# A change to a kernel

A Trainium2 kernel in raw Bass. Each change is traced through the code before it is run; then its result is given, and at the end why.

## The inputs

The reference program's inputs, by name, type and shape:

~~~text
x: float32 [4, 512, 512]
cond_2048: float32 [4, 512]
fside_BxSx1_0: float32 [4, 512, 1]
L0_cond_ada_w: float32 [512, 3072]
L0_cond_ada_b: float32 [3072]
L0_cond_qkv_w: float32 [512, 6144]
L0_cond_qkv_b: float32 [6144]
L0_cond_out_w: float32 [2048, 512]
L0_cond_out_b: float32 [512]
L0_cond_ffn_w1: float32 [512, 2048]
L0_cond_ffn_b1: float32 [2048]
L0_cond_ffn_w2: float32 [2048, 512]
L0_cond_ffn_b2: float32 [512]
L1_cond_b: float32 [512]
L2_cond_coupling: float32 [512, 512]
L2_cond_bias: float32 [512]
~~~

## The kernel

This version passes the check below. Parts that the changes do not touch are left out, as marked.

~~~python
import concourse.bass as bass
from concourse import mybir
from contextlib import ExitStack
F32 = mybir.dt.float32
I32 = mybir.dt.int32
BF16 = mybir.dt.bfloat16
F32R = mybir.dt.float32r
ACT = mybir.ActivationFunctionType
ALU = mybir.AluOpType
AX = mybir.AxisListType
P = 128
B, T, D = 4, 512, 512
TC, DC = T // P, D // P
NTILE = B * TC
HEADS, DH = 16, 128
INNER = HEADS * DH
MLP = 2048
MC = MLP // P
QSCALE = DH ** -0.5
LN_EPS = 1e-6
# ... lines 21 to 27 stand in the diff
        self.nc, self.ends = nc, {}
        def sb(name, shape, dt=F32):
            tensor = ctx.enter_context(nc.sbuf_tensor(name, shape, dt))
            self.ends[name] = nc.sbuf_base
            return tensor
        self.tok = sb("tok", [P, NTILE, D])
        self.acc = sb("acc", [P, NTILE, D])
        self.feat = sb("feat", [P, DC, B, T])
        self.gate = sb("gate", [P, 2, B, D])
        self.work = sb("work", [P, 22400])
        self.ident = sb("ident", [P, P])
        self.sel = sb("sel", [B, B, P])
        self.condT = sb("condT", [P, DC, B])
        self.adaT = sb("adaT", [P, 4, DC, B])
        self.out_b = sb("out_b", [P, D])
        self.b2 = sb("b2", [P, D])
        self.vecT = sb("vecT", [P, VECS])
        self.b1T = self.vecT[:, 0:MC]
        self.emb_s = self.vecT[:, MC:MC + NTILE]
        self.convbT = self.vecT[:, 32:32 + DC]
        self.cbiasT = self.vecT[:, 36:36 + DC]
        self.qkv_bT = self.vecT[:, 40:40 + 3 * HEADS].rearrange("p (t h) -> p t h", t=3)
        self.stats = sb("stats", [P, NTILE, 6])
        self.mv = sb("mv", [P, NTILE, 2])
        self.rstd = sb("rstd", [P, 2, NTILE])
        self.small = sb("small", [P, 64])
        self.psum = [ctx.enter_context(nc.psum_tensor(f"bank{i}", [P, 512], F32)) for i in range(8)]
        self.const_ready = ctx.enter_context(nc.semaphore("const_ready"))
        self.vec_loaded = ctx.enter_context(nc.semaphore("vec_loaded"))
        self.vecT_ready = ctx.enter_context(nc.semaphore("vecT_ready"))
        self.x_reloaded = [ctx.enter_context(nc.semaphore(f"x_reloaded{b}")) for b in range(B)]
        self.w1_loaded = ctx.enter_context(nc.semaphore("w1_loaded"))
        self.coupling_loaded = ctx.enter_context(nc.semaphore("coupling_loaded"))
    def rounded(self, name, within, start, shape):
        n = 1
        for k in within.shape[1:]:
            n *= k
        first = self.ends[within.name] - 4 * (n - start)
        return self.nc.alloc_sbuf_tensor_at(name, [P] + shape, F32R, offset=first)
    def cut(self, start, shape):
        n = 1
        for s in shape:
            n *= s
        flat = self.work[:, start:start + n]
        if len(shape) == 1:
            return flat
        names = "abc"[:len(shape)]
        return flat.rearrange(f"p ({' '.join(names)}) -> p {' '.join(names)}",
                              **{k: v for k, v in zip(names, shape)})
def layernorm_engines(nc, ctx, mem, block_name, src, shift, norm, cond_ready):
    def sem(name):
        return ctx.enter_context(nc.semaphore(f"{block_name}_{name}"))
    stat, var_ready, std_ready, norm_ready, turned, act_out, dve_out = (
        sem(n) for n in ("stat", "var_ready", "std_ready", "norm_ready", "turned", "act_out", "dve_out"))
    bank = mem.psum[4:8]
    def dve(e, src_ready):
        for b in range(B):
# ... lines 85 to 92 left out
            e.tensor_scalar(mem.rstd[:, 0, b * TC:(b + 1) * TC], mem.mv[:, b * TC:(b + 1) * TC, 1],
                            LN_EPS, None, ALU.add).then_inc(var_ready, 1)
# ... lines 95 to 100 left out
            for n, t in enumerate(tiles):
                e.tensor_scalar(norm[:, b % 2, n], src[:, t], mem.mv[:, t, 0:1],
                                mem.rstd[:, 1, t:t + 1], ALU.subtract, ALU.mult).then_inc(norm_ready, 1)
            cond_ready(e)
            for c in (1, 3):
                e.wait_ge(turned, DC * b + c + 1)
                e.tensor_scalar(mem.feat[:, c, b], bank[c][:, :], mem.adaT[:, shift + 1, c, b:b + 1],
                                mem.adaT[:, shift, c, b:b + 1], ALU.mult, ALU.add).then_inc(dve_out, 1)
    def act(e):
        for b in range(B):
# ... lines 111 to 114 left out
            for c in (0, 2):
                e.wait_ge(turned, DC * b + c + 1)
                e.activation(mem.feat[:, c, b], bank[c][:, :], ACT.Identity,
                             bias=mem.adaT[:, shift, c, b:b + 1],
                             scale=mem.adaT[:, shift + 1, c, b:b + 1]).then_inc(act_out, 1)
    def pe(e):
        for b in range(B):
            e.wait_ge(norm_ready, TC * (b + 1))
            for c in range(DC):
                if b >= 1:
                    e.wait_ge(act_out if c % 2 == 0 else dve_out, 2 * (b - 1) + c // 2 + 1)
                for n in range(TC):
                    last = e.transpose(bank[c][:, n * P:(n + 1) * P], norm[:, b % 2, n, c * P:(c + 1) * P],
                                       mem.ident[:, :])
                last.then_inc(turned, 1)
    return dve, act, pe, turned, act_out, dve_out
def prepare(nc, mem, a):
# ... lines 132 to 135 left out
    ada_b, cond = rows[:, 0:6 * D], rows[:, 6 * D:7 * D]
    vec_rows = mem.cut(19456, [P])[0:VECS]
    with ExitStack() as ctx:
        def sem(name):
            return ctx.enter_context(nc.semaphore(name))
        x_loaded = [sem(f"x_loaded{b}") for b in range(B)]
        w_loaded = [sem(f"ada_w_loaded{n}") for n in range(6)]
        cond_loaded, adab_loaded, zeroed = sem("cond_loaded"), sem("adab_loaded"), sem("zeroed")
        rows_loaded, rows_turned = sem("rows_loaded"), sem("rows_turned")
        cond_turned, condT_ready = sem("cond_turned"), sem("condT_ready")
        ada_done, ada_ready, ada_turned, adaT_ready = (sem(n) for n in ("ada_done", "ada_ready", "ada_turned", "adaT_ready"))
        gate_done, gate_ready = sem("gate_done"), sem("gate_ready")
        turned_bank, bank = mem.psum[2], mem.psum
# ... lines 149 to 154 left out
        def _(e):
            e.dma_start(cond, a["cond"]).then_inc(cond_loaded, 16)
            e.dma_start(ada_b, a["ada_b"].rearrange("(o n) -> o n", o=1).broadcast_to((B, 6 * D))).then_inc(adab_loaded, 16)
            at = 0
            for name in ("ffn_b1", "fside", "conv_b", "bias", "qkv_b"):
# ... lines 160 to 170 left out
        def _(e):
# ... lines 172 to 174 left out
            e.affine_select(out=mem.ident[:, :], in_=mem.ident[:, :], compare_op=ALU.not_equal, fill=1.0,
                            base=0, pattern=[[-1, P]], channel_multiplier=1).then_inc(mem.const_ready, 1)
            e.affine_select(out=mem.sel[:, :, :], in_=mem.sel[:, :, :], compare_op=ALU.not_equal, fill=1.0,
                            base=0, pattern=[[-1, B], [0, P]], channel_multiplier=1).then_inc(mem.const_ready, 1)
        @block.scalar
        def _(e):
# ... lines 181 to 184 left out
            for k in range(2):
                for b in range(B):
                    e.wait_ge(gate_done, k * B + b + 1)
                    e.activation(mem.gate[:, k, b], bank[b % 2][:, :], ACT.Copy).then_inc(gate_ready, 1)
        @block.tensor
        def _(e):
            e.wait_ge(mem.const_ready, 2)
            e.wait_ge(cond_loaded, 16)
            for c in range(DC):
                last = e.transpose(turned_bank[:, c * B:(c + 1) * B], cond[:, c * P:(c + 1) * P], mem.ident[0:B, 0:B])
            last.then_inc(cond_turned, 1)
            e.wait_ge(rows_loaded, 80)
            e.transpose(bank[3][:, 256:256 + VECS], vec_rows, mem.ident[0:VECS, 0:VECS]).then_inc(rows_turned, 1)
            e.wait_ge(condT_ready, 1)
            for n in range(6):
# ... lines 200 to 202 left out
                for c in range(DC):
                    last = e.matmul(bank[n % 2][0:B, :], mem.condT[:, c], ada_w[:, c, n * D:(n + 1) * D],
                                    start=(c == 0), stop=(c == DC - 1))
                last.then_inc(ada_done, 1)
            e.wait_ge(ada_ready, 6)
            for i, part in enumerate(PARTS):
                for c in range(DC):
                    at = part * D + c * P
                    last = e.transpose(bank[3][:, (i * DC + c) * B:(i * DC + c + 1) * B], ada[:, at:at + P],
                                       mem.ident[0:B, 0:B])
            last.then_inc(ada_turned, 1)
            ln_pe(e)
            for k, part in enumerate((2, 5)):
                for b in range(B):
                    if k * B + b >= 2:
                        e.wait_ge(gate_ready, k * B + b - 1)
                    e.matmul(bank[b % 2][:, :], mem.sel[:, b, :], ada[:, part * D:(part + 1) * D],
                             start=True, stop=True).then_inc(gate_done, 1)
        @block.vector
        def _(e):
# ... lines 223 to 225 left out
            e.tensor_copy(mem.vecT[:, :], bank[3][:, 256:256 + VECS]).then_inc(mem.vecT_ready, 1)
            e.wait_ge(adab_loaded, 16)
            for n in range(6):
                e.wait_ge(ada_done, n + 1)
                e.tensor_tensor(ada[:, n * D:(n + 1) * D], bank[n % 2][0:B, :], ada_b[:, n * D:(n + 1) * D],
                                ALU.add).then_inc(ada_ready, 1)
            e.wait_ge(ada_turned, 1)
            for i in range(4):
                part = bank[3][:, i * DC * B:(i + 1) * DC * B]
                e.tensor_scalar(mem.adaT[:, i].rearrange("p c b -> p (c b)"), part, float(i % 2), None,
                                ALU.add).then_inc(adaT_ready, 1)
            ln_dve(e, lambda e, b: e.wait_ge(x_loaded[b], 16))
def attention(nc, mem, a):
# ... lines 239 to 252 left out
    q, k = parts("q", T), parts("k", T)
    v_raw = place(T)
    v = parts("v", TC * DH)
    probs = place(TC, T)
    probsT = parts("probsT", TC, T)
    oT = parts("oT", T)
# ... lines 259 to 268 left out
    feat_hi = mem.rounded("feat_hi", mem.tok, 0, [DC, B, T])
    feat_lo = mem.rounded("feat_lo", mem.feat, 0, [DC, B, T])
# ... lines 271 to 275 left out
    with ExitStack() as ctx:
        def sem(name):
            return ctx.enter_context(nc.semaphore(name))
        w_loaded = [sem(f"head_loaded{i}") for i in range(2)]
        scale_set, w_scaled, w_rounded = sem("scale_set"), sem("w_scaled"), sem("w_rounded")
        w_split = [sem(f"head_split{i}") for i in range(2)]
        feat_rounded, x_reloaded = sem("feat_rounded"), mem.x_reloaded
        feat_split = [sem(f"feat_split{b}") for b in range(B)]
        acc_done, bias_scaled, bias_ready = sem("acc_done"), sem("bias_scaled"), sem("bias_ready")
        qkv_done, qk_hi, qkv_ready = sem("qkv_done"), sem("qk_hi"), sem("qkv_ready")
        score_done, max_ready, exp_ready, inv_ready = (
            sem(n) for n in ("score_done", "max_ready", "exp_ready", "inv_ready"))
        v_turned, v_hi, v_ready, p_turned, pT_hi, pT_ready = (
            sem(n) for n in ("v_turned", "v_hi", "v_ready", "p_turned", "pT_hi", "pT_ready"))
        o_done, oT_hi, oT_ready, proj_done = sem("o_done"), sem("oT_hi"), sem("oT_ready"), sem("proj_done")
        bank_qkv, bank_s, bank_o = mem.psum[0:2], mem.psum[2:4], mem.psum[6:8]
        turned_bank = [mem.psum[5], mem.psum[4]] + bank_s
# ... lines 293 to 319 left out
        def _(e):
            def split(i, count, g):
                e.wait_ge(w_loaded[i], 64 * (g + 1))
                wq = w_raw[i].rearrange("p (k t d) -> p k t d", k=DC, t=3)[:, :, 0]
                e.tensor_tensor(wq, wq, scale, ALU.mult).then_inc(w_scaled, 1)
                e.wait_ge(w_scaled, count + 1)
                e.tensor_tensor(w_hi[i][:, :], w_raw[i], ones, ALU.mult).then_inc(w_rounded, 1)
                e.tensor_tensor(ow_hi[i][:, :], ow_raw[i], ones[:, 0:D], ALU.mult).then_inc(w_rounded, 1)
                e.wait_ge(w_rounded, 2 * count + 2)
                e.tensor_tensor(w_lo[i][:, :], w_raw[i], w_hi[i][:, :], ALU.subtract).then_inc(w_split[i], 1)
                e.tensor_tensor(ow_lo[i][:, :], ow_raw[i], ow_hi[i][:, :], ALU.subtract).then_inc(w_split[i], 1)
# ... lines 331 to 334 left out
            for b in (2, 3):
                e.wait_ge(feat_rounded, b + 1)
                e.tensor_tensor(feat_lo[:, :, b], mem.feat[:, :, b], feat_hi[:, :, b], ALU.subtract).then_inc(feat_split[b], 1)
# ... lines 338 to 345 left out
        def pe_qkv(e, g, u, first):
# ... lines 347 to 349 left out
            if first and u < B:
                e.wait_ge(feat_split[b], 1)
            for t in range(3):
                m = n + t
                if not (first and m < 2):
                    e.wait_ge(qkv_ready, 3 * UNITS * g + m - 1)
                for c in range(DC):
                    last = pe_three(e, bank_qkv[m % 2][:, :], (chunk(w_hi[i], c, t), chunk(w_lo[i], c, t)),
                                    (feat_hi[:, c, b], feat_lo[:, c, b]), c == 0, c == DC - 1)
                last.then_inc(qkv_done, 1)
        def pe_project(e, g, u, t, first):
            i, U, m = (u // B) % 2, UNITS * g + u, 5 * u + 1 + t
            if t == 0:
                e.wait_ge(oT_ready, U + 1)
                if not first:
                    e.wait_ge(acc_done, TC * U)
            elif t >= 2:
                e.wait_ge(acc_done, TC * U + t - 1)
            tile = slice(t * P, (t + 1) * P)
            pe_three(e, bank_o[m % 2][:, :], (oT[0][:, tile], oT[1][:, tile]), (ow_hi[i][:, :], ow_lo[i][:, :]),
                     True, True).then_inc(proj_done, 1)
        def pe_pair(e, g, first=False, final=False):
            for u in range(UNITS):
                start = first and u == 0
                U = UNITS * g + u
                if start:
                    pe_qkv(e, g, 0, first)
                e.wait_ge(qkv_ready, 3 * U + 2)
                for t in range(TC):
                    if not (start and t < 2):
                        e.wait_ge(exp_ready, TC * U + t - 1)
                    tile = slice(t * P, (t + 1) * P)
                    pe_three(e, bank_s[t % 2][:, :], (q[0][:, tile], q[1][:, tile]), (k[0][:, :], k[1][:, :]), True, True).then_inc(score_done, 1)
                    if t == 1:
# ... lines 384 to 386 left out
                        for s in range(TC):
                            last = e.transpose(turned_bank[1][:, s * P:(s + 1) * P], v_raw[:, s * P:(s + 1) * P], mem.ident[:, :])
                        last.then_inc(v_turned, 1)
                    if t % 2 == 1 and not start:
                        for n in (t - 1, t):
                            pe_project(e, g, u - 1, n, first and u == 1)
                if not (final and u == UNITS - 1):
                    pe_qkv(e, g, u + 1, first)
                e.wait_ge(exp_ready, TC * U + TC)
                for s in range(TC):
                    if s == 1:
                        e.wait_ge(v_ready, U + 1)
                    for t in range(TC):
                        last = e.transpose(turned_bank[s][:, t * P:(t + 1) * P], probs[:, t, s * P:(s + 1) * P],
                                           mem.ident[:, :])
                    last.then_inc(p_turned, 1)
                if not start:
                    e.wait_ge(acc_done, TC * U - 1)
                for s in range(TC):
                    e.wait_ge(pT_ready, TC * U + s + 1)
                    keys = slice(s * DH, (s + 1) * DH)
                    last = pe_three(e, bank_o[(5 * u) % 2][:, :], (v[0][:, keys], v[1][:, keys]),
                                    (probsT[0][:, s], probsT[1][:, s]), s == 0, s == TC - 1)
                last.then_inc(o_done, 1)
# ... lines 411 to 414 left out
        def _(e):
            pe_pair(e, 0, first=True)
# ... lines 417 to 419 left out
        def act_qkv(e, g, u):
# ... lines 421 to 423 left out
            for t in range(2):
                e.wait_ge(qkv_done, 3 * U + t + 1)
                e.activation((q, k)[t][0][:, :], bank_qkv[(3 * u + t) % 2][:, :], ACT.Identity,
                             bias=pair_bias[:, t, i:i + 1]).then_inc(qk_hi, 1)
            e.wait_ge(qkv_done, 3 * U + 3)
            e.wait_ge(qkv_ready, 3 * U + 2)
            e.activation(v_raw, bank_qkv[(3 * u + 2) % 2][:, :], ACT.Identity,
                         bias=pair_bias[:, 2, i:i + 1]).then_inc(qkv_ready, 1)
        def act_pair(e, g, first=False, final=False):
            for u in range(UNITS):
                U = UNITS * g + u
                start = first and u == 0
                if start:
                    act_qkv(e, g, 0)
                for t in range(TC):
                    e.wait_ge(max_ready, TC * U + t + 1)
                    if t == 0 and not start:
                        e.wait_ge(p_turned, TC * U)
                        if not (first and u == 1):
                            e.wait_ge(inv_ready, U - 1)
                    e.activation(probs[:, t], bank_s[t % 2][:, :], ACT.Exp, bias=nmax[:, t:t + 1],
# ... lines 445 to 459 left out
        def _(e):
# ... lines 461 to 463 left out
            act_pair(e, 0, first=True)
# ... lines 465 to 467 left out
        def dve_rest(e, out, bank, hi):
            return e.tensor_tensor(out, bank[:, :], hi, ALU.subtract)
        def dve_qk(e, g, u):
            i, U = (u // B) % 2, UNITS * g + u
            for t in range(2):
                e.wait_ge(qk_hi, 2 * U + t + 1)
                hi, lo = (q, k)[t]
                e.scalar_tensor_tensor(out=lo[:, :], in0=bank_qkv[(3 * u + t) % 2][:, :], scalar=pair_bias[:, t, i:i + 1],
                                       in1=hi[:, :], op0=ALU.add, op1=ALU.subtract).then_inc(qkv_ready, 1)
                if t == 0:
                    e.wait_ge(qkv_ready, 3 * U + 1)
        def dve_bias(e, i, head):
            e.tensor_scalar(pair_bias[:, :, i:i + 1], mem.qkv_bT[:, :, bass.ds(head, 1)], 0.0, None, ALU.add).then_inc(bias_ready, 1)
        def dve_project(e, g, u, tiles, first):
            b, U = u % B, UNITS * g + u
            for t in tiles:
                e.wait_ge(proj_done, TC * U + t + 1)
                tile = mem.acc[:, b * TC + t]
                e.scalar_tensor_tensor(out=tile, in0=bank_o[(5 * u + 1 + t) % 2][:, :], scalar=rinv[:, t:t + 1],
                                       in1=mem.out_b[:, :] if first and u < B else tile,
                                       op0=ALU.mult, op1=ALU.add).then_inc(acc_done, 1)
        def dve_pair(e, g, first=False, final=False):
            for u in range(UNITS):
                U = UNITS * g + u
                start = first and u == 0
                if start:
                    dve_qk(e, g, 0)
                for t in range(TC):
# ... lines 496 to 499 left out
                    if t % 2 == 1 and not start:
                        dve_project(e, g, u - 1, (t - 1, t), first)
# ... lines 502 to 506 left out
                if u == 0:
                    if not first:
                        e.wait_ge(qkv_ready, 3 * U)
                        dve_bias(e, 1, 2 * g + 1)
                elif u == B and not final:
# ... lines 512 to 514 left out
                dve_rest(e, v[1][:, :], turned_bank[1], v[0][:, :]).then_inc(v_ready, 1)
# ... lines 516 to 522 left out
            if final:
                dve_project(e, g, UNITS - 1, range(TC), first)
        @block.vector
        def _(e):
            for b in (0, 1):
                e.wait_ge(feat_rounded, b + 1)
                e.tensor_tensor(feat_lo[:, :, b], mem.feat[:, :, b], feat_hi[:, :, b], ALU.subtract).then_inc(feat_split[b], 1)
            e.tensor_scalar(mem.qkv_bT[:, 0], mem.qkv_bT[:, 0], QSCALE, None, ALU.mult).then_inc(bias_scaled, 1)
# ... lines 531 to 535 left out
            dve_pair(e, 0, first=True)
# ... lines 537 to 539 left out
def feed_forward(nc, mem, a):
    w1 = mem.cut(13952, [DC, MLP])
    w2 = mem.cut(0, [MC, D])
    hT = [mem.cut(8192 + i * T, [T]) for i in range(2)]
    norm = mem.work[:, 9216:9216 + 2 * TC * D].rearrange("p (r t d) -> p r t d", r=2, t=TC)
    ffn = [mem.cut(9216 + i * D, [D]) for i in range(TC)]
    with ExitStack() as ctx:
        def sem(name):
            return ctx.enter_context(nc.semaphore(name))
        w2_loaded, gated, resid = sem("w2_loaded"), sem("gated"), sem("resid")
        h_done, hT_ready, y_done, y_out, gated_ffn, x_added = (
            sem(n) for n in ("h_done", "hT_ready", "y_done", "y_out", "gated_ffn", "x_added"))
        ffn_added = sem("ffn_added")
        ln_dve, ln_act, ln_pe, turned, act_out, dve_out = layernorm_engines(nc, ctx, mem, "ln2", mem.acc, 2, norm, lambda e: None)
        bank_h, bank_y = mem.psum[0:2], mem.psum[4:8]
# ... lines 555 to 559 left out
        def _(e):
            for t in range(NTILE):
                e.wait_ge(resid, t + 1)
                e.tensor_tensor(mem.tok[:, t], mem.tok[:, t], mem.acc[:, t], ALU.add).then_inc(x_added, 1)
        @block.tensor
        def _(e):
# ... lines 566 to 570 left out
            def batch(b):
                def hidden(m):
                    if m >= 2:
                        e.wait_ge(hT_ready, MC * b + m - 1)
                    for c in range(DC):
                        last = e.matmul(bank_h[m % 2][:, :], w1[:, c, m * P:(m + 1) * P],
                                        mem.feat[:, c, bass.ds(b, 1)].rearrange("p o t -> p (o t)"),
                                        start=(c == 0), stop=(c == DC - 1))
                    last.then_inc(h_done, 1)
                hidden(0)
                for m in range(MC):
# ... lines 582 to 584 left out
                    for t in range(TC):
                        if m == 0 and t == 0 and not isinstance(b, int):
                            e.wait_ge(y_out, TC * b)
                        last = e.matmul(bank_y[t][:, :], hT[m % 2][:, t * P:(t + 1) * P], w2[:, m],
                                        start=(m == 0), stop=(m == MC - 1))
                    last.then_inc(y_done, 1)
# ... lines 591 to 594 left out
        def _(e):
            ln_act(e)
            e.preload_act_table(ACT.Gelu)
            with e.Fori(0, B) as b:
                for m in range(MC):
# ... lines 600 to 602 left out
                    e.activation(hT[m % 2], bank_h[m % 2][:, :], ACT.Gelu, bias=mem.b1T[:, m:m + 1]).then_inc(hT_ready, 1)
        @block.vector
        def _(e):
            def gate_residual(e, b):
                for t in range(b * TC, (b + 1) * TC):
                    e.tensor_tensor(mem.acc[:, t], mem.acc[:, t], mem.gate[:, 0, b], ALU.mult).then_inc(gated, 1)
                e.wait_ge(mem.x_reloaded[b], 16)
                for t in range(b * TC, (b + 1) * TC):
                    e.wait_ge(gated, t + 1)
                    e.tensor_tensor(mem.acc[:, t], mem.acc[:, t], mem.tok[:, t], ALU.add).then_inc(resid, 1)
# ... lines 613 to 616 left out
            def batch(b):
# ... lines 618 to 620 left out
                for t in range(TC):
                    e.tensor_tensor(ffn[t], bank_y[t][:, :], mem.b2[:, :], ALU.add).then_inc(y_out, 1)
                gate = mem.gate[:, 1, bass.ds(b, 1)].rearrange("p o d -> p (o d)")
                for t in range(TC):
                    e.wait_ge(y_out, TC * b + t + 1)
                    e.tensor_tensor(ffn[t], ffn[t], gate, ALU.mult).then_inc(gated_ffn, 1)
                for t in range(TC):
                    e.wait_ge(gated_ffn, TC * b + t + 1)
                    tile = mem.tok[:, bass.ds(TC * b + t, 1)].rearrange("p o d -> p (o d)")
                    e.tensor_tensor(tile, tile, ffn[t], ALU.add).then_inc(ffn_added, 1)
# ... lines 631 to 633 left out
def convolution(nc, mem, a):
    coupling = mem.cut(0, [DC, D])
    couplingT = mem.cut(2048, [DC, D])
    with ExitStack() as ctx:
        def sem(name):
            return ctx.enter_context(nc.semaphore(name))
        turned, copied, tap, tap1 = sem("x_turned"), sem("x_copied"), sem("tap"), sem("tap_first")
        c_turned = sem("coupling_turned")
        bank = mem.psum[0:4]
# ... lines 643 to 645 left out
            e.dma_start(coupling, a["coupling"].rearrange("(c p) n -> p c n", p=P)).then_inc(mem.coupling_loaded, 16)
        @block.tensor
        def _(e):
            n = 0
            for b in range(B):
                for c in range(DC):
                    if n >= 4:
                        e.wait_ge(tap, n - 3)
                    for t in range(TC):
                        last = e.transpose(bank[n % 4][:, t * P:(t + 1) * P], mem.tok[:, b * TC + t, c * P:(c + 1) * P],
                                           mem.ident[:, :])
                    last.then_inc(turned, 1)
                    n += 1
            e.wait_ge(mem.coupling_loaded, 16)
            for c in range(DC):
                for r in range(DC):
                    last = e.transpose(mem.psum[4 + c][:, r * P:(r + 1) * P], coupling[:, r, c * P:(c + 1) * P],
                                       mem.ident[:, :])
                last.then_inc(c_turned, 1)
        @block.scalar
        def _(e):
            for n in range(B * DC):
                b, c = n // DC, n % DC
                e.wait_ge(turned, n + 1)
                e.activation(mem.feat[:, c, b], bank[n % 4][:, :], ACT.Identity,
                             bias=mem.convbT[:, c:c + 1]).then_inc(copied, 1)
            for c in range(DC):
                e.wait_ge(c_turned, c + 1)
                e.activation(couplingT[:, c], mem.psum[4 + c][:, :], ACT.Copy).then_inc(copied, 1)
        @block.vector
        def _(e):
            for n in range(B * DC):
                b, c = n // DC, n % DC
                x = bank[n % 4]
                e.wait_ge(copied, n + 1)
                for back in range(B):
                    if back:
                        e.wait_ge(tap1, n * (B - 1) + back)
                    out = mem.feat[:, c, b, back:]
                    e.scalar_tensor_tensor(out=out, in0=x[:, 0:T - back], scalar=mem.condT[:, c, B - 1 - back:B - back],
                                           in1=out, op0=ALU.mult, op1=ALU.add).then_inc(tap if back == B - 1 else tap1, 1)
def coupled_scan(nc, mem, a):
    N = DC * B
    QT = P // 4
    couplingT = mem.cut(2048, [DC, D])
    at = [4096]
    def state(n=N):
        at[0] += n
        return mem.cut(at[0] - n, [n])
    q, q2, q3, q4, q_new = (state() for _ in range(5))
    p, p2, p3, p4, p_new = (state() for _ in range(5))
    v = [state() for _ in range(4)]
    dq = [state() for _ in range(3)]
# ... lines 699 to 706 stand in the diff
    Q, PP = [q, q2, q3, q4], [p, p2, p3, p4]
# ... lines 708 to 780 stand in the diff
                return x[:, :, bass.ds(t, 1)].rearrange("p n o -> p (n o)")
            def step(t, first=False, last=False):
                before = 0 if first else OPS * t - 1
                done = {}
                count = [0]
                def signal(name, instruction):
                    count[0] += 1
                    done[name] = count[0]
# ... lines 789 to 855 stand in the diff
    def place(*shape):
        n = 1
        for k in shape:
            n *= k
        at[0] += n
        return mem.cut(at[0] - n, list(shape))
    ones, before = place(P), place(P)
    eq, rank, one_row = place(NTILE, D), place(2, D), place(D)
    nmax, rsum, rinv = place(NTILE), place(NTILE), place(NTILE)
    count, bit_value, left = (place(B) for _ in range(3))
    candidate, found, bit, taken, next_bit = (place(B).bitcast(I32) for _ in range(5))
    ones16 = place(P).bitcast(BF16)[:, 0:P]
    unused = [place(D) for _ in range(B)]
    mask = [mem.cut(2 * P + b * TC * D // 2, [TC * D // 2]).bitcast(BF16) for b in range(B)]
    row_count, row_before, offset = place(NTILE), place(NTILE), place(NTILE)
    emb_t = mem.gate[:, 0]
    with ExitStack() as ctx:
        def sem(name):
            return ctx.enter_context(nc.semaphore(name))
        emb_loaded, const, turned, copied, max_ready, exp_ready, inv_ready, soft, prod, adj_ready = (
            sem(n) for n in ("emb_loaded", "topk_const", "x4_turned", "x4_copied", "row_max", "row_exp", "row_inv",
                             "row_soft", "adj_product", "adj_ready"))
        mask_ready, summed, counted, chosen = sem("mask_ready"), sem("summed"), sem("counted"), sem("chosen")
        tie, tie_sum, ranked, picked, masked, stored = (
            sem(n) for n in ("tie", "tie_sum", "ranked", "picked", "masked", "stored"))
        bank = mem.psum[0:4]
        block = ctx.enter_context(nc.Block())
        BITS = 31
        STEPS = BITS + 2
        @block.sync
        def _(e):
            for b in range(B):
                e.dma_start(emb_t[:, b], a["cond"][b:b + 1].broadcast_to((P, D))).then_inc(emb_loaded, 16)
            y = a["out"].rearrange("b (t p) d -> b p t d", p=P)
            for b in range(B):
                e.wait_ge(masked, TC * (b + 1))
                e.dma_start(y[b], mem.tok[:, b * TC:(b + 1) * TC]).then_inc(stored, 16)
            e.wait_ge(stored, 16 * B)
        @block.gpsimd
        def _(e):
            e.memset(ones, 1.0).then_inc(const, 1)
            e.memset(ones16, 1.0).then_inc(const, 1)
            e.memset(before, 1.0).then_inc(const, 1)
            e.wait_ge(const, 3)
            e.affine_select(out=before, in_=before, compare_op=ALU.is_gt, fill=0.0, base=0,
                            pattern=[[1, P]], channel_multiplier=-1).then_inc(const, 1)
            for n in range(NTILE):
                t = n % TC
                e.wait_ge(prod, n + 1)
                diag = mem.acc[:, n, t * P:(t + 1) * P]
                e.affine_select(out=diag, in_=diag, compare_op=ALU.not_equal, fill=-3.0e38, base=0,
                                pattern=[[-1, P]], channel_multiplier=1).then_inc(adj_ready, 1)
            for n in range(NTILE):
                e.wait_ge(picked, n + 1)
                e.tensor_tensor(mem.tok[:, n], mem.tok[:, n], eq[:, n], ALU.add).then_inc(masked, 1)
        @block.tensor
        def _(e):
            for n in range(NTILE):
# ... lines 914 to 916 left out
                for c in range(DC):
                    last = e.transpose(bank[n % 4][:, c * P:(c + 1) * P], mem.feat[:, c, b, t * P:(t + 1) * P],
                                       mem.ident[:, :])
                last.then_inc(turned, 1)
            e.wait_ge(const, 4)
            def sum_masks(step, first=False):
                for b in range(B):
                    if not first:
                        e.wait_ge(counted, B * (step - 1) + b + 1)
                    e.wait_ge(mask_ready, B * step + b + 1)
                    for t in range(TC):
                        last = e.matmul(mem.psum[b][:, :], ones16, mask[b][:, t * D:(t + 1) * D],
                                        start=(t == 0), stop=(t == TC - 1))
                    last.then_inc(summed, 1)
            sum_masks(0, first=True)
            with e.Fori(1, STEPS) as step:
                sum_masks(step)
            e.wait_ge(tie, TC - 1)
            e.matmul(mem.psum[5][:, 0:NTILE], before, row_count, start=True, stop=False)
            e.matmul(mem.psum[5][:, 0:NTILE], ones, row_before, start=False, stop=True).then_inc(tie_sum, 1)
        @block.scalar
        def _(e):
            e.preload_act_table(ACT.Exp)
            for n in range(NTILE + 1):
                if n < NTILE:
                    e.wait_ge(turned, n + 1)
                    e.activation(mem.tok[:, n], bank[n % 4][:, :], ACT.Copy).then_inc(copied, 1)
                if n >= 1:
                    e.wait_ge(max_ready, n)
                    e.activation(mem.acc[:, n - 1], mem.tok[:, n - 1], ACT.Exp, bias=nmax[:, n - 1:n],
                                 accum_out=rsum[:, n - 1:n]).then_inc(exp_ready, 1)
            with e.Fori(0, STEPS) as step:
                for b in range(B):
                    e.wait_ge(summed, B * step + b + 1)
                    e.activation(unused[b], mem.psum[b][:, :], ACT.Copy, accum_out=count[:, b:b + 1]).then_inc(counted, 1)
        @block.vector
        def _(e):
            e.wait_ge(emb_loaded, 16 * B)
            def weigh(n):
# ... lines 956 to 959 left out
                e.tensor_scalar(mem.acc[:, n], mem.acc[:, n], rinv[:, n:n + 1], T ** -0.5, ALU.mult, ALU.mult).then_inc(soft, 1)
                e.wait_ge(soft, n + 1)
                e.scalar_tensor_tensor(out=mem.acc[:, n], in0=emb_t[:, b], scalar=mem.emb_s[:, n:n + 1],
                                       in1=mem.acc[:, n], op0=ALU.mult, op1=ALU.mult).then_inc(prod, 1)
# ... lines 964 to 987 left out
            chain(e.tensor_scalar(found, count, float(TOPK), -1.0, ALU.is_lt, ALU.mult))
# ... lines 989 to 993 left out
            with e.Fori(1, BITS) as k:
                done = [0]
                def link(instruction):
                    instruction.then_inc(chosen, 1)
                    done[0] += 1
                def need(n):
                    e.wait_ge(chosen, CHAIN * k + (head - CHAIN) + n)
                link(e.tensor_scalar(bit, bit, 1, None, ALU.logical_shift_right))
                need(1)
                for g in range(2):
                    pair = slice(2 * g, 2 * g + 2)
                    link(e.tensor_tensor(next_bit[:, pair], found[:, pair], bit[:, pair], ALU.bitwise_xor))
                for g in range(2):
                    pair = slice(2 * g, 2 * g + 2)
                    e.wait_ge(counted, B * k + 2 * g + 2)
                    link(e.scalar_tensor_tensor(out=taken[:, pair], in0=count[:, pair], scalar=float(TOPK),
                                                in1=bit_value[:, pair], op0=ALU.is_ge, op1=ALU.mult))
                    need(done[0])
                    link(e.tensor_tensor(candidate[:, pair], next_bit[:, pair], taken[:, pair], ALU.bitwise_xor))
                    link(e.tensor_tensor(found[:, pair], found[:, pair], taken[:, pair], ALU.bitwise_xor))
                    if g == 1:
                        link(e.tensor_scalar(bit_value, bit_value, 0.5, None, ALU.mult))
                        need(done[0])
                    else:
                        need(done[0] - 1)
                    compare_candidate(g)
                assert done[0] == CHAIN
            steps[0] = head + CHAIN * (BITS - 1)
            e.wait_ge(counted, B * (BITS + 1))
            chain(e.scalar_tensor_tensor(out=taken, in0=count, scalar=float(TOPK), in1=bit_value,
                                         op0=ALU.is_ge, op1=ALU.mult))
# ... lines 1025 to 1028 left out
            e.wait_ge(counted, B * STEPS)
            chain(e.tensor_scalar(left, count, -1.0, float(TOPK), ALU.mult, ALU.add))
            for n in range(NTILE):
                b = n // TC
                last = e.tensor_scalar(eq[:, n], mem.acc[:, n], threshold[:, b:b + 1], None, ALU.is_equal, ALU.add,
                                       accum_out=row_count[:, n:n + 1])
            chain(last)
            rows, sums = (r.rearrange("p (b t) -> p t b", b=B) for r in (row_count, row_before))
            chain(e.memset(sums[:, 0], 0.0))
            for t in range(1, TC):
                e.tensor_tensor(sums[:, t], sums[:, t - 1], rows[:, t - 1], ALU.add).then_inc(tie, 1)
                e.wait_ge(tie, t)
            e.wait_ge(tie_sum, 1)
            chain(e.tensor_copy(offset, mem.psum[5][:, 0:NTILE]))
            for n in range(NTILE):
                b = n // TC
                e.tensor_tensor_scan(rank[:, n % 2], one_row, eq[:, n], offset[:, n:n + 1], ALU.mult, ALU.add).then_inc(ranked, 1)
                e.wait_ge(ranked, 2 * n + 1)
                e.scalar_tensor_tensor(out=eq[:, n], in0=rank[:, n % 2], scalar=left[:, b:b + 1], in1=eq[:, n],
                                       op0=ALU.is_le, op1=ALU.mult).then_inc(ranked, 1)
                e.wait_ge(ranked, 2 * n + 2)
                e.scalar_tensor_tensor(out=eq[:, n], in0=mem.acc[:, n], scalar=threshold[:, b:b + 1], in1=eq[:, n],
                                       op0=ALU.is_gt, op1=ALU.add).then_inc(picked, 1)
INPUTS = {"x": "x", "cond": "cond_2048", "fside": "fside_BxSx1_0", "ada_w": "L0_cond_ada_w", "ada_b": "L0_cond_ada_b",
          "qkv_w": "L0_cond_qkv_w", "qkv_b": "L0_cond_qkv_b", "out_w": "L0_cond_out_w", "out_b": "L0_cond_out_b",
          "ffn_w1": "L0_cond_ffn_w1", "ffn_b1": "L0_cond_ffn_b1", "ffn_w2": "L0_cond_ffn_w2", "ffn_b2": "L0_cond_ffn_b2",
          "conv_b": "L1_cond_b", "coupling": "L2_cond_coupling", "bias": "L2_cond_bias"}
def program(nc, a):
    with ExitStack() as ctx:
        mem = Memory(nc, ctx)
# ... lines 1059 to 1064 left out
def kernel(**inputs):
# ... lines 1066 to 1074 left out
    a["out"] = nc.dram_tensor("out", (B, T, D), F32, kind="ExternalOutput").ap()
# ... lines 1076 to 1078 left out
~~~

## The check

Each version is built for the chip and then run in the instruction-level simulator with its race detector on. The run must end, and the outputs must be finite and agree with the reference within bounds. A version can fail by a data race, a semaphore race, a deadlock, NaN or inf, wrong values, a read of memory that it has not written, or a refusal by the build. The simulator fills memory that was never written with NaN and refuses most reads of bytes that still belong to an earlier tile.

## Change 1, to the kernel above

~~~diff
--- before.py
+++ after.py
@@ -21,7 +21,7 @@
 TOPK = 5120
 H_STEP, EPSILON, ALPHA, BETA, CLAMP = 0.01, 0.08, 0.7, 0.8, 20.0
 P_SHIFT = ALPHA / BETA
-KEEP_WARM = 8
+KEEP_WARM = 4
 VECS = MC + NTILE + 2 * DC + 3 * HEADS
 class Memory:
     def __init__(self, nc, ctx):
@@ -699,8 +699,9 @@
     square, cubic, drive, bias, dq_sum, v_mid, v_ends, v_sum, lessp0, lessp, lead_dq = (
         state() for _ in range(11))
     lead, base, partial = ([state() for _ in range(2)] for _ in range(3))
-    tanh_q = state()
-    back = [state(P) for _ in range(2)]
+    tanh_q = [state() for _ in range(2)]
+    back = [state(P // 2) for _ in range(2)]
+    HALF = [slice(h * N // 2, (h + 1) * N // 2) for h in range(2)]
     idle = mem.cut(at[0], [P]).bitcast(BF16)[:, 0:P]
     x = mem.feat[:, :, :, :].rearrange("p c b t -> p (c b) t")
     C = [H_STEP / 2, H_STEP / 2, H_STEP, H_STEP / 6]
@@ -708,73 +709,80 @@
     with ExitStack() as ctx:
         def sem(name):
             return ctx.enter_context(nc.semaphore(name))
-        set_up, vec, q_ready, q_clipped, v_ready, p_ready, square_ready, lessp_ready = (
-            sem(n) for n in ("scan_set_up", "vec", "q_ready", "q_clipped", "v_ready", "p_ready", "square_ready",
-                             "lessp_ready"))
-        tanh_ready, m_ready, dq_ready, v_mid_ready, v_ends_ready = (
-            sem(n) for n in ("tanh_ready", "m_ready", "dq_ready", "v_mid_ready", "v_ends_ready"))
-        STEPS = 6
+        set_up, vec, q_ready, q_clipped, v_ready, p_ready, lessp_ready = (
+            sem(n) for n in ("scan_set_up", "vec", "q_ready", "q_clipped", "v_ready", "p_ready", "lessp_ready"))
+        tanh_ready, m_ready, dq_ready, v_sums_ready = (
+            sem(n) for n in ("tanh_ready", "m_ready", "dq_ready", "v_sums_ready"))
+        STEPS = 10
         assert (T - 2) % STEPS == 0
+        bank = [mem.psum[0:2], mem.psum[2:4]]
         block = ctx.enter_context(nc.Block())
         @block.scalar
         def _(e):
             e.preload_act_table(ACT.Tanh)
             with e.Fori(0, T) as t:
                 for i in range(4):
-                    e.wait_ge(q_ready, 4 * t + i + 1)
-                    e.activation(tanh_q, Q[i] if i else q_new, ACT.Tanh).then_inc(tanh_ready, 1)
+                    for h in range(2):
+                        e.wait_ge(q_ready, 8 * t + 2 * i + h + 1)
+                        e.activation(tanh_q[i % 2][:, HALF[h]], (Q[i] if i else q_new)[:, HALF[h]],
+                                     ACT.Tanh).then_inc(tanh_ready, 1)
         @block.tensor
         def _(e):
-            e.wait_ge(set_up, 4 + B)
+            e.wait_ge(set_up, 6 + B)
+            def share(i, half, chunks):
+                for c in chunks:
+                    for j in range(4):
+                        cols = couplingT[:, c].rearrange("p (s j k) -> p j s k", s=DC, j=4)[:, j, 2 * half:2 * half + 2]
+                        last = e.matmul(bank[i % 2][half][QT * j:QT * j + B, 0:P // 2],
+                                        tanh_q[i % 2][:, B * c:B * c + B], cols,
+                                        start=(c == 0), stop=(c == DC - 1), tile_position=(0, QT * j))
+                return last
             with e.Fori(0, T) as t:
                 for i in range(4):
-                    e.wait_ge(tanh_ready, 4 * t + i + 1)
-                    for c in range(DC):
-                        for j in range(4):
-                            cols = couplingT[:, c].rearrange("p (s j k) -> p j s k", s=DC, j=4)[:, j]
-                            last = e.matmul(mem.psum[i % 2][QT * j:QT * j + B, 0:P], tanh_q[:, B * c:B * c + B], cols,
-                                            start=(c == 0), stop=(c == DC - 1), tile_position=(0, QT * j))
-                    last.then_inc(m_ready, 1)
+                    e.wait_ge(tanh_ready, 8 * t + 2 * i + 1)
+                    share(i, 0, (0, 1))
+                    share(i, 1, (0,))
+                    e.wait_ge(tanh_ready, 8 * t + 2 * i + 2)
+                    share(i, 0, (2, 3)).then_inc(m_ready, 1)
+                    share(i, 1, (1, 2, 3)).then_inc(m_ready, 1)
                     for _ in range(KEEP_WARM):
-                        e.matmul(mem.psum[2][:, 0:P], idle, idle, start=True, stop=True)
+                        e.matmul(mem.psum[4][:, 0:P], idle, idle, start=True, stop=True)
         @block.gpsimd
         def _(e):
-            e.wait_ge(set_up, 5 + B)
+            e.wait_ge(set_up, 7 + B)
             with e.Fori(0, T) as t:
                 for i in range(4):
-                    if i == 0:
-                        e.wait_ge(q_clipped, t + 1)
-                    else:
-                        e.wait_ge(q_ready, 4 * t + i + 1)
-                    e.tensor_tensor(square, Q[i], Q[i], ALU.mult).then_inc(square_ready, 1)
+                    if i > 0:
+                        e.wait_ge(q_ready, 8 * t + 2 * i + 2)
+                        if i == 1:
+                            e.wait_ge(q_clipped, t + 1)
+                        e.tensor_tensor(dq[i - 1], Q[i], q, ALU.subtract).then_inc(dq_ready, 1)
                     if i < 3:
                         e.wait_ge(p_ready, 3 * t + i + 1)
                         e.tensor_tensor(lessp, drive, PP[i + 1], ALU.subtract).then_inc(lessp_ready, 1)
-                    if i > 0:
-                        e.tensor_tensor(dq[i - 1], Q[i], q, ALU.subtract).then_inc(dq_ready, 1)
                     if i == 2:
                         e.wait_ge(v_ready, 4 * t + 3)
-                        e.tensor_tensor(v_mid, v[1], v[2], ALU.add).then_inc(v_mid_ready, 1)
+                        e.tensor_tensor(v_mid, v[1], v[2], ALU.add).then_inc(v_sums_ready, 1)
                     if i == 3:
                         e.wait_ge(v_ready, 4 * t + 4)
-                        e.tensor_tensor(v_ends, v[0], v[3], ALU.add).then_inc(v_ends_ready, 1)
+                        e.tensor_tensor(v_ends, v[0], v[3], ALU.add).then_inc(v_sums_ready, 1)
         @block.vector
         def _(e):
-            e.memset(mem.psum[0][:, 0:P], 0.0).then_inc(set_up, 1)
-            e.memset(mem.psum[1][:, 0:P], 0.0).then_inc(set_up, 1)
+            for n in range(4):
+                e.memset(mem.psum[n][:, 0:P // 2], 0.0).then_inc(set_up, 1)
             e.memset(idle, 0.0).then_inc(set_up, 1)
             cond = mem.condT[:, :, :].rearrange("p c b -> p (c b)")
             e.tensor_scalar(p, cond, -P_SHIFT, None, ALU.add).then_inc(set_up, 1)
             for b in range(B):
                 e.tensor_scalar(bias.rearrange("p (c b) -> p c b", b=B)[:, :, b], mem.cbiasT, -P_SHIFT, None,
                                 ALU.add).then_inc(set_up, 1)
-            e.wait_ge(set_up, 4 + B)
-            e.tensor_copy(q_new, cond).then_inc(q_ready, 1)
+            e.wait_ge(set_up, 6 + B)
+            e.tensor_copy(q_new, cond).then_inc(q_ready, 2)
             e.tensor_tensor(drive, x[:, :, 0], bias, ALU.add).then_inc(set_up, 1)
             e.tensor_copy(q, cond).then_inc(q_clipped, 1)
-            e.wait_ge(set_up, 5 + B)
+            e.wait_ge(set_up, 7 + B)
             e.wait_ge(q_clipped, 1)
-            OPS = 29
+            OPS = 37
             def fma(out, in0, scalar, in1, op1=ALU.add):
                 return e.scalar_tensor_tensor(out=out, in0=in0, scalar=scalar, in1=in1, op0=ALU.mult, op1=op1)
             def x_at(t):
@@ -789,67 +797,91 @@
                     instruction.then_inc(vec, 1)
                 def need(*names):
                     e.wait_ge(vec, before + max(done[n] for n in names))
+                def half(i, h, beside):
+                    e.wait_ge(m_ready, 8 * t + 2 * i + h + 1)
+                    signal("back", e.transpose(back[h], bank[i % 2][h][:, 0:P // 2]))
+                    back_at = done["back"]
+                    beside()
+                    done["back"] = back_at
+                    need("back", "base")
+                    coupled = back[h].rearrange("p (c r) -> p c r", c=DC // 2)[:, :, 0:B]
+                    to = Q[i + 1] if i < 3 else q_new
+                    fma(to[:, HALF[h]].rearrange("p (c b) -> p c b", b=B), coupled, C[i],
+                        base[i % 2][:, HALF[h]].rearrange("p (c b) -> p c b", b=B)).then_inc(q_ready, 1)
+                def nothing():
+                    pass
                 for i in range(4):
                     qi, pi, c, even = Q[i], PP[i], C[i], i % 2
-                    fma(v[i], pi, -BETA, qi).then_inc(v_ready, 1)
-                    if i == 0:
-                        signal("lessp0", e.tensor_tensor(lessp0, drive, p, ALU.subtract))
-                    if i < 3:
+                    def p_stage():
                         e.wait_ge(v_ready, 4 * t + i + 1)
                         fma(PP[i + 1], v[i], c * EPSILON, p).then_inc(p_ready, 1)
+                    def next_lead():
+                        e.wait_ge(lessp_ready, 3 * t + i + 1)
+                        signal(f"lead{i + 1}", fma(lead[1 - even], lessp, C[i + 1], q))
                     if i == 0:
-                        need("lessp0")
-                        signal("lead0", fma(lead[0], lessp0, c, q))
-                    e.wait_ge(square_ready, 4 * t + i + 1)
+                        if not first:
+                            e.wait_ge(q_ready, 8 * t + 2)
+                            e.tensor_scalar(q, q_new, CLAMP, -CLAMP, ALU.min, ALU.max).then_inc(q_clipped, 1)
+                        signal("lessp0", e.tensor_tensor(lessp0, drive, p, ALU.subtract))
+                        e.wait_ge(q_clipped, t + 1)
+                    if i == 3:
+                        signal("partial3", fma(partial[0], qi, c, lead_dq))
+                    signal("square", e.tensor_tensor(square, qi, qi, ALU.mult))
+                    if i == 0:
+                        signal("lead0", fma(lead[0], q, c, q))
+                    elif i < 3:
+                        signal("partial", fma(partial[even], qi, c, lead[even]))
+                    if i > 0:
+                        fma(v[i], pi, -BETA, qi).then_inc(v_ready, 1)
+                    need("square")
                     signal("cubic", fma(cubic, square, -1 / 3, qi, ALU.mult))
-                    if i < 3:
-                        need(f"lead{i}")
-                        signal("partial", fma(partial[even], qi, c, lead[even]))
-                    if i == 1 and not first:
-                        signal("trace", e.tensor_tensor(x_at(t - 1), x_at(t - 1), q, ALU.add))
+                    if i == 0:
+                        need("lead0")
+                        signal("partial", fma(partial[0], lessp0, c, lead[0]))
+                        fma(v[0], p, -BETA, q).then_inc(v_ready, 1)
+                    elif i < 3:
+                        p_stage()
                     if i < 3:
                         need("partial", "cubic")
                         signal("base", fma(base[even], cubic, c, partial[even]))
-                        e.wait_ge(lessp_ready, 3 * t + i + 1)
-                        signal(f"lead{i + 1}", fma(lead[1 - even], lessp, C[i + 1], q))
-                    if i == 2:
-                        e.wait_ge(dq_ready, 3 * t + 2)
-                        signal("dq_sum", fma(dq_sum, dq[1], 2.0, dq[0]))
-                        need("dq_sum", "lead3")
-                        signal("lead_dq", fma(lead_dq, dq_sum, 1 / 3, lead[1]))
-                    if i == 3:
-                        need("lead_dq")
-                        signal("partial3", fma(partial[0], qi, c, lead_dq))
+                        half(i, 0, p_stage if i == 0 else next_lead)
+                        if i == 1 and not first:
+                            signal("trace", e.tensor_tensor(x_at(t - 1), x_at(t - 1), q, ALU.add))
+                        if i == 2:
+                            e.wait_ge(dq_ready, 3 * t + 2)
+                            signal("dq_sum", fma(dq_sum, dq[1], 2.0, dq[0]))
+                        def lead_with_dq():
+                            need("dq_sum", "lead3")
+                            signal("lead_dq", fma(lead_dq, dq_sum, 1 / 3, lead[1]))
+                        half(i, 1, (next_lead, nothing, lead_with_dq)[i])
+                    else:
+                        e.wait_ge(dq_ready, 3 * t + 3)
+                        signal("partial", fma(partial[1], dq[2], 1 / 3, partial[0]))
                         if not last:
                             signal("drive", e.tensor_tensor(drive, x_at(t + 1), bias, ALU.add))
-                        need("partial3", "cubic")
-                        signal("partial", fma(partial[1], cubic, c, partial[0]))
-                        e.wait_ge(v_mid_ready, t + 1)
-                        e.wait_ge(v_ends_ready, t + 1)
-                        signal("v_sum", fma(v_sum, v_mid, 2.0, v_ends))
                         need("partial")
-                        e.wait_ge(dq_ready, 3 * t + 3)
-                        signal("base", fma(base[1], dq[2], 1 / 3, partial[1]))
+                        signal("base", fma(base[1], cubic, c, partial[1]))
+                        def sum_v():
+                            e.wait_ge(v_sums_ready, 2 * t + 2)
+                            signal("v_sum", fma(v_sum, v_mid, 2.0, v_ends))
+                        half(3, 0, sum_v)
                         need("v_sum")
                         signal("p_new", fma(p_new, v_sum, C[3] * EPSILON, p))
-                        need("p_new")
-                        signal("p", e.tensor_scalar(p, p_new, CLAMP - P_SHIFT, -CLAMP - P_SHIFT, ALU.min, ALU.max))
-                    e.wait_ge(m_ready, 4 * t + i + 1)
-                    signal("back", e.transpose(back[even], mem.psum[even][:, 0:P]))
-                    need("back", "base")
-                    coupled = back[even].rearrange("p (c r) -> p c r", c=DC)[:, :, 0:B]
-                    to = Q[i + 1] if i < 3 else q_new
-                    fma(to.rearrange("p (c b) -> p c b", c=DC), coupled, c,
-                        base[even].rearrange("p (c b) -> p c b", c=DC)).then_inc(q_ready, 1)
-                    e.wait_ge(q_ready, 4 * t + i + 2)
-                e.tensor_scalar(q, q_new, CLAMP, -CLAMP, ALU.min, ALU.max).then_inc(q_clipped, 1)
-                e.wait_ge(q_clipped, t + 2)
+                        def clip_p():
+                            need("p_new")
+                            signal("p", e.tensor_scalar(p, p_new, CLAMP - P_SHIFT, -CLAMP - P_SHIFT, ALU.min, ALU.max))
+                        half(3, 1, clip_p)
+                    if i < 3:
+                        e.wait_ge(q_ready, 8 * t + 2 * i + 4)
                 assert last or count[0] == OPS - first, count
             step(0, first=True)
             with e.Fori(0, (T - 2) // STEPS) as k:
                 for n in range(STEPS):
                     step(k * STEPS + (1 + n))
             step(T - 1, last=True)
+            e.wait_ge(q_ready, 8 * T + 2)
+            e.tensor_scalar(q, q_new, CLAMP, -CLAMP, ALU.min, ALU.max).then_inc(q_clipped, 1)
+            e.wait_ge(q_clipped, T + 1)
             e.tensor_tensor(x_at(T - 1), x_at(T - 1), q, ALU.add).then_inc(vec, 1)
 def top_k(nc, mem, a):
     at = [0]
~~~

### Trace

1. Hunks in order.
 - `KEEP_WARM` goes from 8 to 4.
 - `tanh_q` becomes two [16] states, `back` two [64] states, and `HALF` is two 8-column slices.
 - Semaphores: `square_ready` is dropped, `v_mid_ready` and `v_ends_ready` merge into `v_sums_ready`, `STEPS` is 10, and `bank` is `psum[0:2]`, `psum[2:4]`.
 - ScalarE does tanh by halves.
 - PE fills two banks per stage through `share`; idle matmuls go to bank 4.
 - GpSimd loses `square`, and `dq` moves ahead of `lessp`.
 - VectorE: four PSUM memsets, `q_ready` begins at 2, `OPS = 37`, stages are reordered, and the clip of `q` moves to the start of the next step and after the last one.

2. Counts. Signals per full step:
 - i=0: lessp0, square, lead0, cubic, partial, base, back, back, lead1 = 9.
 - i=1: square, partial, cubic, base, back, lead2, trace, back = 8.
 - i=2: square, partial, cubic, base, back, lead3, dq_sum, back, lead_dq = 9.
 - i=3: partial3, square, cubic, partial, drive, base, back, v_sum, p_new, back, p = 11.

 The sum is 37 = `OPS`. Step 0 lacks trace, giving 36 = `OPS - first`, and `before = OPS * t - 1` is 36 at t=1. 510 divided by 10 is 51, so the assert on `STEPS` holds.

3. Set-up. Four bank memsets, idle, p and four biases make 6+B, and `drive` makes 7+B. One engine issues them in that order, so PE's `6 + B` covers the memsets and `idle`, and GpSimd's `7 + B` covers `drive`. `.then_inc(q_ready, 2)` raises a compute semaphore by two. Is that legal? The Trainium skill's constraint list says compute semaphores go by 1, but its main force is the DMA multiple of 16; no printed line limits the builder's value. This remains a small risk.

4. `q_ready`. It starts at 2, with two increments per stage and eight per step. ScalarE waits `8 * t + 2 * i + h + 1`: at t=0, i=0 that is 1 and 2; at i=1, 3 and 4, which are `half(0,0)` and `half(0,1)`. VectorE waits `8 * t + 2 * i + 4`: 4 after stage 0. The next step waits 8(t+1)+2, which is the last half of stage 3. At the end, 8T+2 matches. All increments come from VectorE, so no other increment can meet these waits.

5. PE layout. `cols` has feature index s·128 + j·32 + k, with s in {2·half, 2·half+1}, giving 64 columns. Output rows are 32j to 32j+3. The 32×32 block transpose of [128, 64] puts row 32j+b, column 32s+k at partition 32j+k, column 32s+b. `coupled` takes r=32, c=2, first four: two chunks by four batches, eight columns, equal to `HALF[h]`. Columns 0:64 of all partitions were memset, so the unwritten rows read as zeros.

6. PE chunks. `share(i, 0, (0, 1))` and `share(i, 1, (0,))` read `tanh_q` columns 0:8 after the first half's increment; the others follow the second. Each bank sees c=0,1,2,3 with `start` at 0 once per quadrant, in separate banks, so does interleaving clear another group's bits? The zero region is one bank by the quadrants written, so it does not. The first `m_ready` is on the last matmul of half 0, and matmuls complete in program order. Counts are 8t+2i+h+1, as VectorE waits.

7. Bank collisions. VectorE transposes `bank[i % 2][0]` while PE writes `bank[i % 2][1]`: different banks. Stage i+2 rewrites `bank[i % 2]` only after a tanh that waited for `half(i+1, 0)`, whose update follows both transposes of stage i. Bank 4 has no other user in this scan; its earlier user is ScalarE's `couplingT` copy, which that engine runs ahead of the first tanh PE waits for.

8. `tanh_q[i % 2]` overwritten at stage i: ScalarE waits for `half(i-1, 0)`, which waited for `m_ready` of stage i-1, issued on PE after all of stage i-2's matmuls. At i=0 the partner is stage 2 of the previous step, with the same chain through stage 3.

9. VectorE same-engine reads with no direct wait. The skill's Vector page warns that DRAIN alone does not make these safe, so each needs a wait on the writer or on a later Vector operation (the queue is strict FIFO).
 - `lead[1]`, written in `half(0,1)`, is read by `partial` at i=1: between them is the wait 8t+4 on the update issued after `lead1`.
 - `lead[0]` from `half(1,0)`: wait 8t+6.
 - p2, written beside `half(0,0)`, read by v[1]: wait 8t+4. p3 and p4 precede similar waits.
 - `lead_dq` read by `partial3`: wait 8t+8.
 - `partial[0]` from `partial3`: `need("square")`, a later count.
 - `lessp0`: `need("lead0")`, later again.
 - `p` from `clip_p`: the next step's 8t+2 wait follows a later update. `drive` likewise.

 Every such read is closed.

10. GpSimd ordering, t=0. i=0: waits p_ready 1, given by `p_stage` beside `half(0,0)`; lessp_ready 1 then releases `next_lead` in `half(0,1)`. i=1: q_ready 4, q_clipped 1, dq[0], p_ready 2, lessp_ready 2, used in `half(1,0)`. i=2: q_ready 6, dq[1], p_ready 3, lessp_ready 3, then v_ready 3. i=3: q_ready 8, dq[2], v_ready 4. VectorE waits dq_ready 2, then 3, and v_sums_ready 2, all produced without needing what it withholds. There is no cycle.

11. Can GpSimd overwrite `lessp` too early? Its i=1 write follows q_ready 8t+4, whose update follows `next_lead` of stage 0; i=2 follows 8t+6, after stage 1's. The next step's first write follows a later `p_ready`. The `dq` and `v_mid` rewrites are likewise behind later `q_ready` values.

12. Can VectorE overwrite what GpSimd reads? `q` is rewritten at the next step after dq_ready 3t+3 was waited on. `drive` is rewritten at i=3 after lessp_ready 3t+3. `v` entries are rewritten after v_sums_ready 2t+2. `q2`..`q4` are covered by dq_ready and by the tanh-to-`m_ready` chain.

13. Late clip. At t≥1, `q` is clipped from `q_new`, and q_clipped reaches t+1: 1 from set-up plus t. At the end it is T+1, as waited. `trace` at i=1 adds that `q` to x(t-1), the same value as before. Tanh still reads unclipped `q_new` at i=0.

14. Arithmetic. Stage 0: q·c + q, plus lessp0·c, plus cubic·c; formerly the same terms in another order. Stage 3: lead_dq + q4·c + dq[2]/3 + cubic·c, also reordered. Only rounding differs, though the later top-k could feel it. `square` is the same product on VectorE.

15. Space and operands. The new states take 32+128 columns where 16+256 stood, so `idle` moves lower. Transposes are whole 32 blocks, `scalar_tensor_tensor` views are [128, 2, 4] on all sides, and no GpSimd operand lies in PSUM.

16. Weighing. Nothing traced fails. What remains is the increment of 2 and the rounding. The riskiest new access is the read of `lead[1]` at stage 1 without its own `need`, closed by `e.wait_ge(q_ready, 8 * t + 2 * i + 4)`. The forecast is a pass.

Verdict before the run: it passes the check (chance of passing: 84 in 100).

### Result

The version passed the check.

## Why change 1 passed

A near version failed with a data race:

~~~text
RaceCondition: Single-core race (core 0)
READ(work) without proper synchronization with prior op WRITE(work) which is DVE instruction #1405, but this READ is only synchronized with DVE instructions through #1404.
Prior Instruction I-7120 : DVE TensorTensor wait:S[q_clipped]>=1 out=[dt.float32@work_set+4496:[[22400, 128], [1, 16]]] in=[dt.float32@work_set+4400:[[22400, 128], [1, 16]], dt.float32@work_set+4176:[[22400, 128], [1, 16]]] op=AluOpType.subtract  update:S[vec]++1
[cut]
~~~

From that version to this one (the hunks that bear on the fault; 3 others are left out):

~~~diff
--- before.py
+++ after.py
@@ -820,26 +820,26 @@
                         signal(f"lead{i + 1}", fma(lead[1 - even], lessp, C[i + 1], q))
                     if i == 0:
-                        signal("lessp0", e.tensor_tensor(lessp0, drive, p, ALU.subtract))
                         if not first:
                             e.wait_ge(q_ready, 8 * t + 2)
                             e.tensor_scalar(q, q_new, CLAMP, -CLAMP, ALU.min, ALU.max).then_inc(q_clipped, 1)
+                        signal("lessp0", e.tensor_tensor(lessp0, drive, p, ALU.subtract))
                         e.wait_ge(q_clipped, t + 1)
+                    if i == 3:
+                        signal("partial3", fma(partial[0], qi, c, lead_dq))
                     signal("square", e.tensor_tensor(square, qi, qi, ALU.mult))
                     if i == 0:
-                        signal("lead0", fma(lead[0], lessp0, c, q))
+                        signal("lead0", fma(lead[0], q, c, q))
                     elif i < 3:
                         signal("partial", fma(partial[even], qi, c, lead[even]))
-                    else:
-                        signal("partial3", fma(partial[0], qi, c, lead_dq))
-                    fma(v[i], pi, -BETA, qi).then_inc(v_ready, 1)
+                    if i > 0:
+                        fma(v[i], pi, -BETA, qi).then_inc(v_ready, 1)
                     need("square")
                     signal("cubic", fma(cubic, square, -1 / 3, qi, ALU.mult))
                     if i == 0:
                         need("lead0")
-                        signal("partial", fma(partial[even], qi, c, lead[even]))
+                        signal("partial", fma(partial[0], lessp0, c, lead[0]))
+                        fma(v[0], p, -BETA, q).then_inc(v_ready, 1)
                     elif i < 3:
                         p_stage()
-                    elif not last:
-                        signal("drive", e.tensor_tensor(drive, x_at(t + 1), bias, ALU.add))
                     if i < 3:
                         need("partial", "cubic")
~~~

The place most easily broken is `lessp0`. VectorE writes it at the head of a step and reads it back a few instructions later. In the passing version the read is in `signal("partial", fma(partial[0], lessp0, c, lead[0]))`, behind `need("lead0")`. Both `square` and `lead0` are issued after `lessp0`, so those waits cover its write. The early operation, `fma(lead[0], q, c, q)`, reads only `q`, which `e.wait_ge(q_clipped, t + 1)` covers.

The near version had `fma(lead[0], lessp0, c, q)` there, with no wait on `vec` in between. In later steps its clip was issued after `lessp0`, so waiting for `q_clipped` covered the write. Step 0 has no clip: `q_clipped` had already reached 1.

The message names the write. Counting the states, 4496 is `lessp0`, 4400 `drive` and 4176 `p`, and the wait is `q_clipped` >= 1. The reader is cut off; it is likely `lead0` of step 0.

The deciding rule comes from the VectorE skill page and the message together: on VectorE, a same-engine read after a write needs a wait or an explicit drain that covers the write. Issue order is not enough.

The trace in hindsight. Step 9 decided it. It took the VectorE skill page's rule and listed the reads without a direct wait. It closed `lessp0` with `need("lead0")`, a line that stands in both versions; for this read, what separates them is that only the passing one reads `lessp0` behind it. The final step ranks `lead[1]` as the riskiest instead; its closing wait, `8 * t + 2 * i + 4`, is 4 at t=0, i=0, and that update is issued after `lead1`.

Recounted: signals 9+8+9+11 = 37, and 36 in step 0; `set_up` 4+1+1+B = 6+B, then 7+B; `q_ready` ends at 2+8T; `q_clipped` ends at 1+(T-1)+1 = T+1; columns 160 against 272.

The pass settles step 3's doubt about an increment of 2 and step 14's about rounding, for the build and the simulator; on a chip, not run.

To carry over. When VectorE operations are reordered, check for each same-engine read which wait covers its write, and repeat this for the first trip, where a skipped operation may have been what made a later wait cover it.
